# A change to a kernel

A Trainium2 kernel in raw Bass. Each change is traced through the code before it is run; then its result is given, and at the end why.

## The inputs

From the reference program:

~~~python
kernel_name = 'mk_vit_tower_postln_d1_tok_img1024_r4_00a3bc'
~~~

The reference program's inputs, by name, type and shape:

~~~text
x: float32 [64, 3, 96, 96]
L0_tok_W: float32 [256, 768]
L0_tok_b: float32 [256]
L0_tok_cls_token: float32 [1, 1, 256]
L0_tok_pos_embed: float32 [1, 37, 256]
L0_attn_Wq: float32 [256, 1024]
L0_attn_Wkv: float32 [256, 2048]
L0_attn_Wout: float32 [1024, 256]
L0_attn_b_out: float32 [256]
L0_attn_pos_emb: float32 [64, 64]
L0_ffn_router_w: float32 [256, 8]
L0_ffn_gate_w: float32 [8, 256, 256]
L0_ffn_up_w: float32 [8, 256, 256]
L0_ffn_down_w: float32 [8, 256, 256]
L0_ffn_shared_gate_w: float32 [256, 512]
L0_ffn_shared_up_w: float32 [256, 512]
L0_ffn_shared_down_w: float32 [512, 256]
~~~

## The kernel

This version passes the check below. Parts that the changes do not touch are left out, as marked.

~~~python
from contextlib import ExitStack
import concourse.bass as bass
from concourse import mybir
ALU = mybir.AluOpType
ACT = mybir.ActivationFunctionType
F32 = mybir.dt.float32
I16 = mybir.dt.int16
I32 = mybir.dt.int32
U32 = mybir.dt.uint32
BF16 = mybir.dt.bfloat16
AX_X = mybir.AxisListType.X
def vit_tower(nc, x, tok_w, tok_b, cls_token, pos_embed, wq, wkv, wout, b_out, cope_emb,
              router_w, gate_w, up_w, down_w, sh_gate_w, sh_up_w, sh_down_w, out):
    P = 128
    IMGS, CH, SIDE, _ = x.shape
    EMB, PD = tok_w.shape
# ... lines 17 to 19 left out
    KE = EMB // P
    KP = PD // P
    INNER = wq.shape[1]
    DH = cope_emb.shape[0]
    HEADS = INNER // DH
    FT = INNER // P
    NEXP, _, FF = gate_w.shape
    SH = sh_gate_w.shape[1] // FF
    FC = SH * KE
# ... lines 29 to 36 left out
    COLS = 2 * ROWS
    FEW = (TPG + LAST) * TOK
    SL = TOK + 2
    KW = ROWS + SL
    BH = 3
    SLOTS_H = 6 * BH
    SCALE = float(DH) ** -0.5
    RNE = 12582912.0
    RNE_EVEN = 25165824.0
    EPS = 1e-5
# ... lines 47 to 54 stand in the diff
    CHUNK = PER * P
    DONE = (G2 - 1) * COLS
    chunks = [(row, (P, P)) for row in range(0, DONE - CHUNK + 1, CHUNK)]
    chunks.append((DONE - DONE % CHUNK, (DONE % CHUNK // PER,) * PER))
    chunks.append((DONE, (ROWS, LAST * TOK)))
    NCH = len(chunks)
    NROW = PER * NCH
    NEW = NCH - 1
    FULL = NCH - 3
    FIRST = PER * NEW
    EARLY = PER * FULL
# ... lines 66 to 72 left out
    with ExitStack() as ctx:
        def sb(name, shape, dt=F32):
            return ctx.enter_context(nc.sbuf_tensor(name, shape, dt))
        def sem(name):
            return ctx.enter_context(nc.semaphore(name))
        tokT = sb("tokT", [P, KP, EMB])
        wq_sb = sb("wq_sb", [P, KE, INNER])
        wkv_sb = sb("wkv_sb", [P, KE, 2 * INNER])
        wout_sb = sb("wout_sb", [P, FT, EMB])
        gu_sb = sb("gu_sb", [P, NEXP, KE, 2, FF])
        down_sb = sb("down_sb", [P, NEXP, KE, EMB])
        sgu_sb = sb("sgu_sb", [P, SH, KE, 2, FF])
        sdown_sb = sb("sdown_sb", [P, FC, EMB])
        rw_sb = sb("rw_sb", [P, KE, NEXP])
        pe_nat = sb("pe_nat", [TOK + 3, EMB])
        posT = sb("posT", [P, KE, TOK + 3])
        cope_nat = sb("cope_nat", [P, DH])
        ident = sb("ident", [P, P])
# ... lines 91 to 108 left out
        v_sb = sb("v_sb", [P, 2, INNER])
        th = sb("th", [P, HEADS, TOK])
        simS = sb("simS", [P, 2, SLOTS_H, TOK])
        gate = sb("gate", [P, HEADS, SL])
# ... lines 113 to 127 left out
        oT = sb("oT", [P, FT, COLS])
        h1 = sb("h1", [P, 2, EMB])
# ... lines 130 to 134 left out
        def places(t, flat_as, size):
            flat = t[:].rearrange(flat_as)
            return [flat[:, n * size:(n + 1) * size] for n in range(flat.shape[1] // size)]
        kv_places = places(wkv_sb, "p k n -> p (k n)", PER * EMB)
        of_keys, of_values = kv_places[:2] + kv_places[4:6], kv_places[2:4] + kv_places[6:]
        rec_places = of_keys + places(wq_sb, "p k n -> p (k n)", PER * EMB) + of_values[:1]
        h1T_places = (places(tokT, "p c e -> p (c e)", KE * CHUNK) + places(patT, "p c n -> p (c n)", KE * CHUNK)
                      + of_values[1:] + places(kT, "p f a r -> p (f a r)", KE * CHUNK))
        y_places = (places(gu_sb, "p x k j f -> p (x k j f)", TOPK * PER * EMB)
                    + places(down_sb, "p x k e -> p (x k e)", TOPK * PER * EMB))
        assert len(kv_places) == 8 and len(rec_places) == NEW and len(h1T_places) >= NCH and len(y_places) >= NCH
        def rec(c, n):
            if c == NEW:
                return h1[:parts_of(c, n), n]
            return rec_places[c][:parts_of(c, n), n * EMB:(n + 1) * EMB]
        def both(c):
            return rec_places[c][:parts_of(c, 0), :PER * EMB].rearrange("p (n e) -> p n e", n=PER)
        def h1T(c):
            return h1T_places[c][:, :KE * CHUNK].rearrange("p (k w) -> p k w", k=KE)
        def y_of(c, j, n):
            at = (j * PER + n) * EMB
            return y_places[c][:parts_of(c, n), at:at + EMB]
        hidS = v_sb[:].rearrange("p b (f w) -> p b f w", f=FC)
        thS = qT[:].rearrange("p f r -> p (f r)")[:, :2 * CHUNK].rearrange("p (i w) -> p i w", i=2)
        sgS = nb[:].rearrange("p h a -> p (h a)")[:, :2 * CHUNK].rearrange("p (i w) -> p i w", i=2)
        def inside(t, flat_as, *shapes):
            flat, at, views = t[:].rearrange(flat_as), 0, []
            for shape in shapes:
# ... lines 163 to 165 left out
                views.append(flat[:, at:at + size].rearrange("p (a b) -> p a b", a=shape[0]))
                at += size
            assert at <= flat.shape[1]
            return views
        rlg, rexp, rsc, rw, one1, one2, chosen = inside(simS, "p i h a -> p (i h a)", *[(NROW, NEXP)] * 7)
        slot8, past = inside(qabs, "p h a -> p (h a)", (NROW, NEXP), (NTX, NEXP))
# ... lines 172 to 189 left out
        found = sb("found", [P, NT])
        tile_no = sb("tile_no", [P, NTX])
        cnt = sb("cnt", [P, 3, NEXP])
        tl = sb("tl", [P, NTX])
        names = sb("names", [P, NT // 4])
        tile_experts = sb("tile_experts", [P, NT // 4], I32)
        place_no = sb("place_no", [P, P])
        def whole_numbers(t, flat_as, *shape):
            flat = t[:].rearrange(flat_as).bitcast(BF16)
            size = shape[0] * shape[1] * shape[2]
            return flat[:, :size].rearrange("p (j t n) -> p j t n", j=shape[0], t=shape[1])
        place_hot = [whole_numbers(wout_sb, "p f e -> p (f e)", TOPK, EARLY, P),
                     whole_numbers(bit, "p i h a -> p (i h a)", TOPK, NROW - EARLY, P)]
        tile_hot = whole_numbers(oT, "p f r -> p (f r)", TOPK, NROW, 2 * NT)
        second = sb("second", [P, NT])
# ... lines 205 to 218 stand in the diff
        vec = sb("vec", [P, NCH, PER])
        neg_mean = sb("neg_mean", [P, NCH, PER])
        rsc2 = sb("rsc2", [P, NCH, PER])
        shift2 = sb("shift2", [P, NCH, PER])
        h_d = nc.dram_tensor("h_d", [G2, P, KE * COLS], F32, kind="Internal").ap()
        h1_d = nc.dram_tensor("h1_d", [REAL, EMB], F32, kind="Internal").ap()
        y_d = nc.dram_tensor("y_d", [TOPK * REAL, EMB], F32, kind="Internal").ap()
        S = ctx.enter_context(nc.psum_tensor("ps_S", [P, 6, 512], F32))
        E = S[:, 4:6]
        X = ctx.enter_context(nc.psum_tensor("ps_X", [P, 2, 512], F32))
# ... lines 229 to 303 left out
        lists_t = sem("lists_t")
# ... lines 305 to 308 left out
        tile_xt = sem("tile_xt")
        tile_xt_sb = sem("tile_xt_sb")
        tile_gu = sem("tile_gu")
        tile_tanh = sem("tile_tanh")
        tile_hid = sem("tile_hid")
# ... lines 314 to 337 left out
        def first(n):
            return isinstance(n, int) and n == 0
        x_rows = x.rearrange("b c (r i) w -> (b c r) (i w)", i=PATCH)
        out_rows = out.rearrange("b t e -> (b t) e")
        def images(p):
            return TPG + LAST if isinstance(p, int) and p == G2 - 1 else 2 * TPG
        def rows_of(g):
            return LAST * TOK if isinstance(g, int) and g == G - 1 else ROWS
        PACKED = DH + LAST * TOK
        def lanes(g):
            return PACKED if isinstance(g, int) and g == G - 1 else ROWS
# ... lines 349 to 360 left out
        def next_first(p):
            return isinstance(p, int) and p == 1
        def last(p):
            return isinstance(p, int) and p == G2 - 1
        def embedded(p, m):
            if isinstance(p, int) and p < 2:
                return X[:, m, :NPAT]
            return X[:, 0, m * NPAT:(m + 1) * NPAT]
# ... lines 369 to 372 left out
        KA_BANKS = [X[:, 0], S[:, 4], S[:, 5], X[:, 1]]
# ... lines 374 to 379 left out
        def across_in(c):
            if c == NEW:
                return X[:NEXP, 0, :width(c)]
            bank = (X[:NEXP, 1], S[:NEXP, 4], S[:NEXP, 5], S[:NEXP, 3])[c // 2] if c < FULL else S[:NEXP, 4]
# ... lines 384 to 387 left out
        def across(c):
            if c == NEW:
                return qT_flat[:NEXP, 6 * CHUNK:]
            flat, at = {0: (kT_flat, 4), 1: (qT_flat, 2)}[c // 4 % 2]
            at += 4 if c == FULL + 1 else c % 4
            return flat[:NEXP, at * CHUNK:at * CHUNK + CHUNK]
# ... lines 394 to 396 left out
        AT = {c: at for at, c in enumerate(ORDER)}
# ... lines 398 to 401 left out
        ROW_AT = {half: at for at, half in enumerate(row_order)}
# ... lines 403 to 409 left out
        ROUTED = X[:, 1]
        def turned_in(c):
            return X[:, 0] if c >= FULL else (S[:, 4], X[:, 0])[c % 2]
        def bank_of(c, f):
            if c == 0 and f == 2:
                return X[:, 0]
            if AT[c] < BEFORE:
                return (S[:, 0], S[:, 1], X[:, 1])[(AT[c] * FC + f) % 3]
            return S[:, f % 2]
        def out_banks(c):
            if AT[c] in (BEFORE - 1, BEFORE + 1, BEFORE + 4):
                return E
            return X if AT[c] == BEFORE + 2 else S[:, 2:4]
# ... lines 423 to 429 left out
        def _(sp):
# ... lines 431 to 458 left out
            sp.dma_start(wout_sb[:, :, :], wout.rearrange("(t p) n -> p t n", p=P)).then_inc(w_o, 16)
            load_x(2, XR)
            sp.dma_start(rw_sb[:, :, :], router_w.rearrange("(t p) e -> p t e", p=P)).then_inc(w_ffn, 16)
            for t in range(KE):
                rows = slice(P * t, P * t + P)
                for j, w in enumerate((sh_gate_w, sh_up_w)):
                    sp.dma_start(sgu_sb[:, :, t, j, :], w[rows, :].rearrange("p (s f) -> p s f", f=FF)
# ... lines 466 to 489 left out
            def load_rec(c):
# ... lines 491 to 493 left out
                sp.dma_start(rec_places[c][:parts, :PER * EMB],
# ... lines 495 to 515 left out
            for b in range(4):
                sp.wait_ge(tile_stored[b], 16 * (NT // 4))
            by_token = y_d.rearrange("(j n) e -> j n e", j=TOPK)
            for c in ORDER:
                row, parts = chunks[c][0], parts_of(c, 0)
                if c == NEW:
                    for n in range(PER):
                        parts = parts_of(c, n)
                        for p0, p1 in even(parts):
                            sp.dma_start(y_places[c][p0:p1, :TOPK * PER * EMB]
# ... lines 526 to 534 left out
            for c in ORDER:
# ... lines 536 to 544 left out
                for p0, p1 in even(parts):
                    sp.dma_start(out_rows[row + PER * p0:row + PER * p1, :].rearrange("(p n) e -> p (n e)", n=PER),
                                 y_places[c][p0:p1, :PER * EMB]).then_inc(stored, 16)
# ... lines 548 to 551 left out
        def _(pool):
            nc.gpsimd.memset(gate[:], 0.0).then_inc(zeroed, 1)
            nc.gpsimd.memset(scan_keep[:], 1.0).then_inc(consts, 1)
            nc.gpsimd.memset(ident[:], 1.0).then_inc(consts, 1)
# ... lines 556 to 608 left out
            nc.gpsimd.memset(xg[:], 0.0).then_inc(xg_zeroed, 1)
# ... lines 610 to 632 left out
            for t in range(NT):
                if t + 6 < NT:
                    pool.wait_ge(tile_gu, t + 3)
# ... lines 636 to 638 left out
            for c in ORDER:
# ... lines 640 to 647 left out
                nc.gpsimd.tensor_tensor(shift2[:parts, c, :per], neg_mean[:parts, c, :per], rsc2[:parts, c, :per],
                                        ALU.mult).then_inc(shift_ready, 1)
        @block.tensor
        def _(pe):
# ... lines 652 to 748 left out
            def turn_weights(g, ahead):
# ... lines 750 to 761 left out
                for j, s in enumerate(IN_TURN):
                    pe.wait_ge(attn_ready, g * 4 + j + 1)
                    for i in range(4):
                        mm = nc.tensor.transpose(S[:r, s, i * r:i * r + r], attn[:r, 4 * s + i], ident[:r, :r])
                    mm.then_inc(at_done, 1)
            def outputs(g, a):
                r = rows_of(g)
                for half in range(2):
                    pe.wait_ge(at_sb, g * 4 + 2 * half + 2)
                    for f in range(4 * half, 4 * half + 4):
                        for odd in range(2):
# ... lines 773 to 775 left out
                            mm = nc.tensor.matmul(S[odd * DH:odd * DH + DH, 4 + half, f % 4 * ROWS:f % 4 * ROWS + r],
                                                  v_sb[:r, a, h * DH:h * DH + DH], weights,
                                                  start=True, stop=True)
                    mm.then_inc(o_done, 1)
            def residual_half(p, bank, m):
                w = images(p) * TOK
                for f in range(FT):
                    mm = nc.tensor.matmul(bank[:, m * COLS:m * COLS + w], wout_sb[:, f, m * P:(m + 1) * P],
                                          oT[:, f, :w], start=(f == 0), stop=(f == FT - 1))
# ... lines 785 to 789 left out
            def by_tokens(p, bank):
                pe.wait_ge(res_ready, p * KE + KE)
                for a in range(2):
                    r = rows_of(p * 2 + a)
                    for m in range(KE):
                        mm = nc.tensor.transpose(bank[:r, a * EMB + m * P:a * EMB + (m + 1) * P],
                                                 resT[:, m, a * ROWS:a * ROWS + r], ident[:])
                mm.then_inc(tok_done, 1)
            def turn(c):
# ... lines 799 to 818 left out
                for k in range(KE):
                    for n in range(PER):
                        parts, at = parts_of(c, n), k * CHUNK + from_col(c, n)
                        mm = nc.tensor.transpose(bank[:, at:at + parts], rec(c, n)[:, k * P:(k + 1) * P],
                                                 ident[:parts, :parts])
# ... lines 824 to 836 left out
            def by_half(t0, t1):
                for t in range(t0, t1):
                    bank, col = logits_at(t)
                    row = from_col(t // PER, t % PER)
                    mm = nc.tensor.transpose(bank[:, col:col + NEXP], across(t // PER)[:, row:row + P],
                                             ident[:NEXP, :NEXP])
# ... lines 843 to 899 left out
            def pair(p, ahead, ahead2):
                if next_first(p):
                    pe.wait_ge(xt_sb, p * 3 + 6)
                else:
                    queries(p, ahead)
# ... lines 905 to 907 left out
                if ahead:
                    turn_weights(p * 2 - 1, True)
                    values(p, 1, 0)
                else:
                    values(p, 1, 0)
                    turn_weights(p * 2 - 1, True)
                    turn(0)
                values(p, 1, 1)
                if not ahead:
# ... lines 917 to 919 left out
                if ahead:
# ... lines 921 to 923 left out
                residual(p - 1, X[:, 1])
                if ahead:
                    keys(p + 1)
                else:
                    for c in range(1, FULL):
                        turn(c)
                turn_weights(p * 2, True)
                if ahead:
# ... lines 932 to 934 left out
                by_tokens(p - 1, X[:, 0])
                if ahead:
# ... lines 937 to 942 left out
                if not ahead:
# ... lines 944 to 955 left out
            def warm_up(n):
                for _ in range(n):
                    nc.tensor.matmul(S[:, 2], ones[:, :], gate[:].rearrange("p h t -> p (h t)")[:, :512],
                                     start=True, stop=True)
            def turn_tok(s):
                pe.wait_ge(w_tok[s], 16)
                for j in range(2):
                    for m in range(KE):
                        mm = nc.tensor.transpose(S[:, 3 + s, j * EMB + m * P:j * EMB + m * P + P],
                                                 w_nat[:, m, (2 * s + j) * P:(2 * s + j + 1) * P], ident[:])
                mm.then_inc(setup_t, 1)
            def embed_part(s):
                pe.wait_ge(setup_sb, s + 1)
                pt = patT[:, :, :].rearrange("p (h c) (b k r) -> p h c b k r", h=2, b=2 * TPG, k=CH)
                for m in range(KE):
                    for k in (2 * s, 2 * s + 1):
                        mm = nc.tensor.matmul(X[:, m, :NPAT], tokT[:, k, m * P:(m + 1) * P],
# ... lines 973 to 989 left out
            for m in range(KE):
                mm = nc.tensor.transpose(S[:, 1, m * n:(m + 1) * n], pe_nat[:, m * P:(m + 1) * P], ident[:n, :n])
# ... lines 992 to 1006 left out
            def shared_out(c):
# ... lines 1008 to 1016 left out
                elif AT[c] == BEFORE + 1:
                    pe.wait_ge(tile_y_sb, NT)
# ... lines 1019 to 1022 left out
                for n in range(PER):
                    parts, col = parts_of(c, n), from_col(c, n)
                    for f in range(FC):
                        mm = nc.tensor.matmul(out_banks(c)[:parts, n, :EMB], hidS[:, (AT[c] + 1) % 2, f, col:col + parts],
# ... lines 1027 to 1029 left out
            def lists_made():
                pe.wait_ge(places_hot, 2 * TOPK)
                pe.wait_ge(tiles_hot, TOPK)
                for t in range(NROW):
                    parts = parts_of(t // PER, t % PER)
                    b, at = (0, t) if t < EARLY else (1, t - EARLY)
                    for j in range(TOPK):
                        mm = nc.tensor.matmul(E[:, 1, :2 * NT], place_hot[b][:parts, j, at], tile_hot[:parts, j, t],
                                              start=(t == 0 and j == 0), stop=(t == NROW - 1 and j == TOPK - 1))
                mm.then_inc(lists_t, 1)
# ... lines 1040 to 1051 left out
            turn(FULL)
            shared_hidden(1, 1, 2)
            turn(FULL + 1)
            shared_hidden(1, 2, 4)
            turn(NEW)
# ... lines 1057 to 1063 left out
            rank(1, EARLY, NROW)
            shared_out(1)
            for c in range(3, FULL - 3):
                shared_hidden(c)
                shared_out(c - 1)
            shared_hidden(NEW, 0, 2)
            lists_made()
            shared_hidden(NEW, 2, 4)
# ... lines 1072 to 1077 stand in the diff
            def experts(four):
                named = nc.tensor.value_load(tile_experts[0:1, bass.ds(four, 1)], min_val=0,
                                             max_val=NEXP ** AT_ONCE - 1)
                of = []
# ... lines 1082 to 1104 stand in the diff
                                          start=(k == 0), stop=(k == KE - 1))
                mm.then_inc(tile_y, 1)
            pe.wait_ge(w_exp, N_W_EXP)
            pe.wait_ge(tiles_named, 1)
            pe.wait_ge(ids_ready, 2)
            transpose_x(0, 0, 0)
            shared_out(NEW)
            transpose_x(1, 0, 1)
# ... lines 1113 to 1126 stand in the diff
                if AT[c] > BEFORE:
                    shared_out(c - 1)
            shared_out(ORDER[-1])
        @block.scalar
        def _(act):
            patch_banks = [S[:, 1], S[:, 2], S[:, 0]]
            second_banks = [S[:, 4], S[:, 5], S[:, 0]]
            q_banks = [S[:, 3], S[:, 0], S[:, 4], S[:, 5]]
            k_banks = [X[:, 0], S[:, 4], S[:, 5], S[:, 4]]
            def patches(p):
                for j, bank in enumerate(second_banks if next_first(p) else patch_banks):
                    act.wait_ge(xt_done, p * 3 + j + 1)
                    nc.scalar.copy(patT[:, 4 * j:4 * j + 4], bank[:, :4 * XR].rearrange("p (c n) -> p c n", n=XR)
                                   ).then_inc(xt_sb, 1)
            def queries(p, s):
                act.wait_ge(q_done, p * 4 + s + 1)
                n = images(p)
                nc.scalar.copy(qT[:, 2 * s:2 * s + 2].rearrange("p f (b t) -> p f b t", t=TOK)[:, :, :n, 1:],
                               of_patches(q_banks[s])[:, :, :n]).then_inc(q_sb, 1)
            def keys(p, s):
                act.wait_ge(k_done, p * 4 + s + 1)
                nc.scalar.copy(kT[:, 2 * s:2 * s + 2, :, :ROWS].rearrange("p f a (b t) -> p (f a) b t", t=TOK)[:, :, :, 1:],
                               k_banks[s][:, :2 * NPAT].rearrange("p (c b t) -> p c b t", c=4, b=TPG)).then_inc(k_sb, 1)
            def score(p, a):
# ... lines 1151 to 1156 left out
                if rows_of(g) < ROWS:
                    nc.scalar.copy(own_place(a, 0, PACKED)[:, :BH], own_scores(0, 0, PACKED)[:, :BH]
                                   ).then_inc(sim_sb, 2)
                    return
                nc.scalar.copy(own_place(a, 0, ROWS), own_scores(2, 0, ROWS)).then_inc(sim_part, 1)
                act.wait_ge(sim_part, g * 2 + 1)
                nc.scalar.copy(own_place(a, 0, 2 * TOK), own_scores(1, 0, 2 * TOK)).then_inc(sim_part, 1)
                act.wait_ge(sim_part, g * 2 + 2)
                nc.scalar.copy(own_place(a, 0, TOK), own_scores(0, 0, TOK)).then_inc(sim_sb, 2)
            def tables_out(p, a):
# ... lines 1167 to 1170 left out
                nc.scalar.copy(table[:r, a, :banks * BH].rearrange("p (k h) t -> p k h t", h=BH),
                               S[:r, :banks, :BH * KW].rearrange("p k (h c) -> p k h c", h=BH)[:, :, :, ROWS:]
                               ).then_inc(table_sb, 1)
            def gates(p, a):
# ... lines 1175 to 1180 left out
                nc.scalar.activation(gate[:r, :n, 1:1 + TOK], th[:r, :n], ACT.Copy, bias=0.5, scale=-0.5
# ... lines 1182 to 1188 left out
            def values(p, a, s):
                act.wait_ge(v_done, p * 4 + 2 * a + s + 1)
                r = rows_of(p * 2 + a)
                nc.scalar.copy(v_sb[:r, a, 512 * s:512 * s + 512], X[:r, 1 - s]
                               ).then_inc(v_ready, 1)
            def weights(g):
                for j, s in enumerate(IN_TURN):
                    act.wait_ge(at_done, g * 4 + j + 1)
                    nc.scalar.copy(attnT[:ROWS, 4 * s:4 * s + 4, :ROWS],
                                   S[:ROWS, s, :4 * ROWS].rearrange("p (h r) -> p h r", h=4)
                                   ).then_inc(at_sb, 1)
            def packed_weights(j):
                r = rows_of(G - 1)
                act.wait_ge(at_done, 4 * (G - 1) + 2 * j + 2)
                nc.scalar.copy(attnT[:r, 4 * j:4 * j + 4, :PACKED],
                               S[:r, 2 + j, :4 * PACKED].rearrange("p (h r) -> p h r", h=4)
                               ).then_inc(at_sb, 2)
            def outputs(g, a):
                r = rows_of(g)
                for half in range(2):
                    act.wait_ge(o_done, g * 2 + half + 1)
                    nc.scalar.copy(oT[:, 4 * half:4 * half + 4, a * ROWS:a * ROWS + r],
# ... lines 1211 to 1217 left out
            def turn(c):
                act.wait_ge(h1t_done, c + 1)
                nc.scalar.copy(h1T(c)[:, :, :width(c)],
                               turned_in(c).rearrange("p (k w) -> p k w", k=KE)[:, :, :width(c)]).then_inc(h1t_sb, 1)
            def logits_out(c):
                act.wait_ge(across_done, FULL + 2 if c == FULL else c + 1)
                nc.scalar.copy(across(c)[:, :width(c)], across_in(c)).then_inc(across_sb, 1)
            def two_logits_out(c):
                act.wait_ge(across_done, c + 2)
                bank = (X[:NEXP, 1], S[:NEXP, 4], S[:NEXP, 5])[c // 2]
                flat, at = (kT_flat, 4 + c) if c < 4 else (qT_flat, c - 2)
                nc.scalar.copy(flat[:NEXP, at * CHUNK:(at + 2) * CHUNK], bank).then_inc(across_sb, 1)
            def regroup(p):
                act.wait_ge(x_in, p * 16 + 16)
                act.wait_ge(xt_done, p * 3)
                nc.scalar.copy(xp_sb[:, :, :].rearrange("p r (i w) -> p r i w", w=PATCH),
                               x_sb[:, :].rearrange("p (i r w) -> p r i w", r=NPH, w=PATCH)).then_inc(xp_ready, 1)
            def first_pair():
                for s in range(4):
                    act.wait_ge(ka_done, s + 1)
                    nc.scalar.copy(kT[:, 2 * s:2 * s + 2, 0, :ROWS], of_group(KA_BANKS[s])).then_inc(ka_sb, 1)
                for s in range(4):
                    act.wait_ge(qa_done, s + 1)
                    nc.scalar.copy(qT[:, 2 * s:2 * s + 2, :ROWS], of_group(QA_BANKS[s])).then_inc(qa_sb, 1)
# ... lines 1242 to 1245 left out
                for s in range(4):
                    act.wait_ge(k_done, s + 1)
                    nc.scalar.copy(kT[:, 2 * s:2 * s + 2, 1, :ROWS], of_group(KB_BANKS[s])).then_inc(k_sb, 1)
# ... lines 1249 to 1251 left out
                for s in range(4):
                    act.wait_ge(q_done, s + 1)
                    nc.scalar.copy(qT[:, 2 * s:2 * s + 2, ROWS:], of_group(QB_BANKS[s])).then_inc(q_sb, 1)
# ... lines 1255 to 1268 left out
            def pair(p, ahead, ahead2):
# ... lines 1270 to 1277 left out
                if ahead:
# ... lines 1279 to 1281 left out
                if not ahead:
# ... lines 1283 to 1286 left out
                if not ahead:
                    turn(0)
# ... lines 1289 to 1296 left out
                if ahead:
                    for s in range(4):
                        keys(p + 1, s)
                else:
                    for c in range(1, FULL):
                        turn(c)
# ... lines 1303 to 1314 left out
            nc.scalar.copy(mx[:], gate[:, :, 0])
# ... lines 1316 to 1326 left out
            def shared_tanh(c, f):
                at, bank = AT[c] * FC + f, bank_of(c, f)
                act.wait_ge(sh_gu, at + 1)
                if at >= 2:
                    act.wait_ge(sh_hid, at - 1)
                if c >= LATE:
                    nc.scalar.activation(thS[:, f % 2, :width(c)], bank[:, :width(c)], ACT.Silu).then_inc(sh_tanh, 1)
# ... lines 1334 to 1348 left out
            turn(FULL)
            shared_tanh(1, 1)
            turn(FULL + 1)
            for f in range(2, FC):
                shared_tanh(1, f)
            turn(NEW)
            for c in range(FULL, NCH):
                logits_out(c)
            shared_tanh(2, 0)
            router_exp(1, EARLY, NROW)
            for f in range(1, FC):
                shared_tanh(2, f)
# ... lines 1361 to 1373 stand in the diff
                of = []
# ... lines 1375 to 1391 stand in the diff
            for t in range(2):
# ... lines 1393 to 1410 stand in the diff
                act.wait_ge(mean2, ROW_AT[half] + 1)
                nc.scalar.activation(y_of(c, 1, n), rec(c, n), ACT.Square, bias=neg_mean[:parts, c, n:n + 1],
                                     accum_out=squares[:parts, c, n:n + 1]).then_inc(var2, 1)
            def normed(c):
                act.wait_ge(shift_ready, AT[c] + 1)
                for n in range(PER):
                    parts = parts_of(c, n)
# ... lines 1418 to 1437 left out
        def _(dve):
# ... lines 1439 to 1453 left out
            def embed(p):
                if not first(p):
                    dve.wait_ge(h_saved, p * 16)
                for m in range(KE):
                    if isinstance(p, int) and p < 2:
# ... lines 1459 to 1468 left out
            def cope(g, a, part):
# ... lines 1470 to 1472 left out
                if part == 1:
                    dve.wait_ge(gate_ready, g + 1)
                    A.did(V.tensor_tensor_scan(flat(u, r)[:, ::-1], flat(scan_keep, r)[:, ::-1],
                                               flat(gate, r)[:, ::-1], 0.0, ALU.mult, ALU.add))
# ... lines 1477 to 1500 left out
                if part == 6:
# ... lines 1502 to 1506 left out
                    A.did(V.tensor_tensor(nb[:r, :hd], qabs[:r, :hd], nb[:r, :hd], ALU.mult))
                    A.settle(g)
                    V.tensor_tensor(looked, looked, centre, ALU.add).then_inc(table_read, 1)
                if part == 7:
                    dve.wait_ge(table_read, g + 1)
                    A.did(V.scalar_tensor_tensor(looked, by_side(simS[:, a], r), SCALE, looked, ALU.mult, ALU.add))
# ... lines 1513 to 1518 left out
            def packed_norm(g):
# ... lines 1520 to 1526 left out
                for j in range(2):
                    of = slice(4 * j, 4 * j + 4)
                    V.tensor_tensor(attn[:r, of, 0], ex[:r, of], rden[:r, of].unsqueeze(2).to_broadcast([r, 4, TOK]),
                                    ALU.mult).then_inc(attn_ready, 2)
            def softmax_norm(g):
# ... lines 1532 to 1537 left out
                N.did(V.tensor_tensor(rdo[:r], rden[:r].unsqueeze(2).to_broadcast([r, HEADS, TPG]),
                                      own_f[:r].unsqueeze(1).to_broadcast([r, HEADS, TPG]), ALU.mult))
# ... lines 1540 to 1543 left out
                for s in IN_TURN:
                    of = slice(4 * s, 4 * s + 4)
                    V.tensor_tensor(attn[:r, of], ex[:r, of].unsqueeze(2).to_broadcast(by_head),
                                    rdo[:r, of].unsqueeze(3).to_broadcast(by_head), ALU.mult
                                    ).then_inc(attn_ready, 1)
                N.end()
            def tables_out(g):
                dve.wait_ge(sim_done, g + 1)
                if first(g) or isinstance(g, int) and g == G - 2:
# ... lines 1553 to 1564 left out
            def norm1(p, bank, part):
                rows = [rows_of(p * 2 + a) for a in range(2)]
                if part == 0:
                    dve.wait_ge(tok_done, p + 1)
                    for a, r in enumerate(rows):
                        M.did(V.bn_stats(st1[:r, a], bank[:r, a * EMB:(a + 1) * EMB]))
# ... lines 1571 to 1576 left out
                if part == 1:
# ... lines 1578 to 1580 left out
                    for a, r in enumerate(rows):
                        V.tensor_scalar(h1[:r, a], bank[:r, a * EMB:(a + 1) * EMB], mv1[:r, a, 0:1], rs1[:r, a:a + 1],
                                        ALU.subtract, ALU.mult).then_inc(h1_ready, 1)
                    M.end()
            def pair(p, ahead):
# ... lines 1586 to 1590 left out
                for part in range(1, 8):
                    cope(ga, 0, part)
                    if ahead and part == 7:
                        embed(p + 1)
                if not ahead:
                    residual(p - 1, X[:, 1])
                softmax_norm(ga)
                if not ahead:
                    for part in range(1, 8):
                        cope(gb, 1, part)
                        if part == 2:
                            norm1(p - 1, X[:, 0], 0)
                        if part == 3:
                            norm1(p - 1, X[:, 0], 1)
                    return
                if before:
                    residual(p - 1, X[:, 1])
                for part in range(1, 6):
                    cope(gb, 1, part)
                if before:
                    norm1(p - 1, X[:, 0], 0)
                cope(gb, 1, 6)
                if before:
                    norm1(p - 1, X[:, 0], 1)
# ... lines 1615 to 1650 left out
            def choose(b, t0, t1):
# ... lines 1652 to 1666 left out
                R.did(V.tensor_tensor(rsc[:, of], rexp[:, of], rinv[:, of].unsqueeze(2).to_broadcast(by), ALU.mult))
                R.settle(0)
                best_first = low_first[:].unsqueeze(1).to_broadcast(by)
                for j, one in enumerate((one1, one2)):
# ... lines 1671 to 1675 left out
                    R.did(V.tensor_tensor(rw[:, of], rw[:, of], best_first, ALU.mult))
# ... lines 1677 to 1682 left out
                    if j == 0:
                        R.did(V.scalar_tensor_tensor(rsc[:, of], one[:, of], -2.0, rsc[:, of], ALU.mult, ALU.add))
                        R.settle(0)
                if b == 1:
                    of_some = slice(FIRST - PER, t1)
                    mask = valid[:, of_some].unsqueeze(2).to_broadcast([P, 2 * PER, NEXP])
                    for one in (one1, one2):
                        R.did(V.tensor_tensor(one[:, of_some], one[:, of_some], mask, ALU.mult))
                    R.settle(0)
                V.tensor_tensor(chosen[:, of], one1[:, of], one2[:, of], ALU.add).then_inc(chosen_ready, 1)
            def slots(b, t0, t1):
# ... lines 1694 to 1702 left out
                R.did(V.tensor_tensor_scan(through[:].rearrange("p e t -> p (e t)"),
                                           keep[:].rearrange("p e t -> p (e t)"),
                                           total[:].rearrange("p e t -> p (e t)"), 0.0, ALU.mult, ALU.add))
# ... lines 1706 to 1717 left out
                for one, product in ((one1, rw), (one2, rsc)):
                    R.did(V.tensor_tensor(product[:, of], one[:, of], slot8[:, of], ALU.mult))
# ... lines 1720 to 1723 left out
                R.did(V.tensor_scalar(of_tile[:, :, of], slotf[:, :, of], -(P - 1) / 2, 1.0 / P, ALU.add, ALU.mult))
# ... lines 1725 to 1727 left out
                R.did(V.scalar_tensor_tensor(in_tile[:, :, of], of_tile[:, :, of], -float(P), slotf[:, :, of],
                                             ALU.mult, ALU.add))
# ... lines 1730 to 1735 left out
            def ids_apart():
                R.did(V.tensor_scalar(id_left[:], ids_f[:], -1.0, float(TOPK * REAL), ALU.mult, ALU.add))
                R.settle(0)
                R.did(V.tensor_scalar(id_hi[:], id_left[:], -31.5, 1.0 / 64, ALU.add, ALU.mult))
# ... lines 1740 to 1742 left out
                R.did(V.scalar_tensor_tensor(id_lo[:], id_hi[:], -64.0, id_left[:], ALU.mult, ALU.add))
                R.settle(0)
            def tile_of_each():
                by = [P, NROW, NEXP]
                first_tile = cnt[:, 2].unsqueeze(1).to_broadcast(by)
                for one, product in ((one1, rw), (one2, rsc)):
                    R.did(V.tensor_tensor(product[:], one[:], first_tile, ALU.mult))
# ... lines 1750 to 1755 left out
            def ids_by_tile(j):
                by_tile = [P, NROW, NT]
                is_tile, hi = tile_hot[:, j, :, NT:], tile_hot[:, j, :, :NT]
                R.did(V.tensor_tensor(is_tile, tile_no[:, :NT].unsqueeze(1).to_broadcast(by_tile),
                                      of_tile[:, j].unsqueeze(2).to_broadcast(by_tile), ALU.is_equal))
                R.settle(0)
                R.did(V.tensor_tensor(hi, is_tile, id_hi[:, j].unsqueeze(2).to_broadcast(by_tile), ALU.mult))
                R.settle(0)
                V.tensor_tensor(is_tile, is_tile, id_lo[:, j].unsqueeze(2).to_broadcast(by_tile), ALU.mult
                                ).then_inc(tiles_hot, 1)
            H = Steps(dve_shared, 0)
            def shared(c, f):
# ... lines 1768 to 1772 left out
                if c >= LATE:
                    V.tensor_tensor(to, thS[:, i, :w], bank[:, CHUNK:CHUNK + w], ALU.mult).then_inc(sh_hid, 1)
                    return
                H.did(V.scalar_tensor_tensor(sgS[:, i, :w], thS[:, i, :w], 1.0, bank[:, :w], ALU.add, ALU.mult))
                H.settle(0)
                V.scalar_tensor_tensor(to, sgS[:, i, :w], 0.5, bank[:, CHUNK:CHUNK + w], ALU.mult, ALU.mult
                                       ).then_inc(sh_hid, 1)
            def shared_sum(c):
                dve.wait_ge(sh_down, AT[c] + 1)
                if c < NEW:
                    V.tensor_tensor(both(c), out_banks(c)[:parts_of(c, 0), :, :EMB], both(c), ALU.add).then_inc(sh_rec, 1)
                    return
                dve.wait_ge(h1_stored, 16 * (G2 + 1))
                for n in range(PER):
                    mm = V.tensor_tensor(rec(c, n), out_banks(c)[:parts_of(c, n), n, :EMB], rec(c, n), ALU.add)
                mm.then_inc(sh_rec, 1)
            W = Steps(dve_tab, 0)
            def tiles():
                tiles_of, through, one8 = cnt[:, 0], cnt[:, 1], cnt[:, 2]
                W.did(V.tensor_scalar(tiles_of, counts[:], (P - 1) / 2, 1.0 / P, ALU.add, ALU.mult))
# ... lines 1793 to 1796 left out
                W.did(V.tensor_tensor_scan(through, one8, tiles_of, 0.0, ALU.mult, ALU.add))
                W.settle(0)
                by_tile = [P, NTX, NEXP]
# ... lines 1800 to 1807 left out
            def tile_names():
                W.settle(0)
                of_place = [tl[:, n:n + NTX - AT_ONCE + 1:4] for n in range(AT_ONCE)]
                W.did(V.tensor_copy(names[:], of_place[-1]))
                for n in range(AT_ONCE - 2, -1, -1):
                    W.settle(0)
                    W.did(V.scalar_tensor_tensor(names[:], names[:], float(NEXP), of_place[n], ALU.mult, ALU.add))
# ... lines 1815 to 1818 left out
            def split_ids():
                dve.wait_ge(lists_t, 1)
                V.tensor_scalar(second[:], E[:, 1, :NT], -64.0, None, ALU.mult).then_inc(ids_split, 1)
                dve.wait_ge(ids_split, 1)
                V.tensor_tensor(found[:], second[:], E[:, 1, NT:2 * NT], ALU.subtract).then_inc(ids_split, 1)
                dve.wait_ge(ids_split, 2)
                V.tensor_scalar(second[:], found[:], float(REAL - TOPK * REAL), -float(REAL), ALU.is_ge, ALU.mult
# ... lines 1826 to 1866 left out
                        ids_by_tile(f - 2)
                shared_sum(c - 1)
            for f in range(2):
                shared(NEW, f)
            tile_names()
            split_ids()
            for f in range(2, FC):
# ... lines 1874 to 1882 stand in the diff
                dve.wait_ge(tile_y, t + 1)
# ... lines 1884 to 1898 stand in the diff
                c, n = divmod(half, PER)
                parts, r = parts_of(c, n), rec(c, n)
                if n == 0:
                    dve.wait_ge(sh_rec, AT[c] + 1)
                    dve.wait_ge(y_in[c], 16 * pieces_of(c))
                L.did(V.scalar_tensor_tensor(r, y_of(c, 0, n), top[:parts, 0, half:half + 1], r, ALU.mult, ALU.add))
                L.settle(0)
                L.did(V.scalar_tensor_tensor(r, y_of(c, 1, n), top[:parts, 1, half:half + 1], r, ALU.mult, ALU.add,
                                             accum_out=total2[:parts, c, n:n + 1]))
                L.settle(0)
                V.tensor_scalar(neg_mean[:parts, c, n:n + 1], total2[:parts, c, n:n + 1], -1.0 / EMB, None, ALU.mult
                                ).then_inc(mean2, 1)
            def routed_terms(half):
# ... lines 1912 to 1915 left out
                for j in range(TOPK):
                    L.did(V.scalar_tensor_tensor(r, y_of(c, j, n), top[:parts, j, half:half + 1], r, ALU.mult, ALU.add))
                    L.settle(0)
            def shared_term(half):
# ... lines 1920 to 1922 left out
                L.did(V.scalar_tensor_tensor(r, out_banks(c)[:parts, n, :EMB], 1.0, r, ALU.mult, ALU.add,
                                             accum_out=total2[:parts, c, n:n + 1]))
                L.settle(0)
                V.tensor_scalar(neg_mean[:parts, c, n:n + 1], total2[:parts, c, n:n + 1], -1.0 / EMB, None, ALU.mult
# ... lines 1927 to 1963 left out
~~~

## The check

Each version is built for the chip and then run in the instruction-level simulator with its race detector on. The run must end, and the outputs must be finite and agree with the reference within bounds. A version can fail by a data race, a semaphore race, a deadlock, NaN or inf, wrong values, a read of memory that it has not written, or a refusal by the build. The simulator fills memory that was never written with NaN and refuses most reads of bytes that still belong to an earlier tile.

## Change 1, to the kernel above

~~~diff
--- before.py
+++ after.py
@@ -47,8 +47,8 @@
     SHIFTS = [32, 16, 8, 4, 2]
     REAL = IMGS * TOK
     NT = (TOPK * REAL - NEXP) // P + NEXP
-    AT_ONCE = 7
-    NTX = NT + AT_ONCE - 4
+    AT_ONCE = 4
+    NTX = NT
     assert NT % 4 == 0 and NEXP == 8 and G % 2 == 0 and G2 > 4
     assert TOK + 1 < 64 and FF == 256 and EMB == 256 and ROWS <= P and XR <= P
     PER = 2
@@ -205,14 +205,13 @@
         ids_x = sb("ids_x", [P, NT], U32)
         ids_y = sb("ids_y", [P, NT], U32)
         spare = attnT[:].rearrange("p h r -> p (h r)")
-        xgT = spare[:, :4 * P].rearrange("p (i k r) -> p i k r", i=2, k=KE)
+        xgT = oT[:].rearrange("p f r -> p (f r)")[:, :4 * EMB].rearrange("p (b k r) -> p b k r", b=4, k=KE)
         YB = 4
-        y_sb = spare[:, 4 * P:4 * P + YB * EMB].rearrange("p (i e) -> p i e", i=YB)
+        y_sb = spare[:, :YB * EMB].rearrange("p (i e) -> p i e", i=YB)
         xg = attn[:].rearrange("p h b j -> p (h b j)")[:, :4 * EMB].rearrange("p (b e) -> p b e", b=4)
-        thg = gate[:].rearrange("p h a -> p (h a)")[:, :2 * FF].rearrange("p (i f) -> p i f", i=2)
-        sg = u[:].rearrange("p h a -> p (h a)")[:, :2 * FF].rearrange("p (i f) -> p i f", i=2)
+        thg = places(gate, "p h a -> p (h a)", FF)[:2] + places(u, "p h a -> p (h a)", FF)[:2]
         hid = q[:].rearrange("p h a -> p (h a)")[:, :2 * FF].rearrange("p (i f) -> p i f", i=2)
-        held = v_sb[:].rearrange("p i (k j f) -> p i k j f", k=KE, j=2)
+        held = places(v_sb, "p i n -> p (i n)", KE * 2 * FF) + places(wout_sb, "p f e -> p (f e)", KE * 2 * FF)
         res_flat = resT[:].rearrange("p m r -> p (m r)")
         total2 = res_flat[:, :NCH * PER].rearrange("p (c n) -> p c n", c=NCH)
         squares = res_flat[:, NCH * PER:2 * NCH * PER].rearrange("p (c n) -> p c n", c=NCH)
@@ -1072,6 +1071,8 @@
             shared_out(FULL - 4)
             def transpose_x(t, turn, b):
                 pe.wait_ge(tile_x[b], turn * 16 + 16)
+                if not isinstance(t, int) or t >= 2:
+                    pe.wait_ge(tile_xt_sb, t - 1)
                 for k in range(KE):
                     mm = nc.tensor.transpose(X[:, b % 2, k * P:(k + 1) * P], xg[:, b, k * P:(k + 1) * P], ident[:])
                 mm.then_inc(tile_xt, 1)
@@ -1082,23 +1083,24 @@
                 for n in range(4):
                     of.append(nc.tensor.snap(named >> (3 * n) & (NEXP - 1)))
                 return of
-            def gate_up_tile(t, i):
+            def gate_up_tile(t, b):
                 pe.wait_ge(tile_xt_sb, t + 1)
                 pe.wait_ge(tile_held, t + 1)
+                w = held[b].rearrange("p (k j f) -> p k j f", k=KE, j=2)
                 for j in range(2):
                     for f in range(KE):
                         for k in range(KE):
-                            mm = nc.tensor.matmul(S[:, i, j * FF + f * P:j * FF + f * P + P],
-                                                  held[:, i, k, j, f * P:f * P + P], xgT[:, i, k],
+                            mm = nc.tensor.matmul(S[:, b, j * FF + f * P:j * FF + f * P + P],
+                                                  w[:, k, j, f * P:f * P + P], xgT[:, b, k],
                                                   start=(k == 0), stop=(k == KE - 1))
                 mm.then_inc(tile_gu, 1)
             def tile(turn, b, ahead, e):
                 t, i = turn * 4 + b, b % 2
-                if ahead >= 3:
-                    transpose_x(t + 3, turn + (b + 3) // 4, (b + 3) % 4)
+                if ahead >= 4:
+                    transpose_x(t + 4, turn + 1, b)
+                if ahead >= 2:
+                    gate_up_tile(t + 2, (b + 2) % 4)
                 pe.wait_ge(tile_hid, t + 1)
-                if ahead >= 2:
-                    gate_up_tile(t + 2, i)
                 for k in range(KE):
                     mm = nc.tensor.matmul(E[:, i, :EMB], hid[:, i, k * P:(k + 1) * P],
                                           down_sb[:, bass.ds(e, 1), k].rearrange("p o f -> p (o f)"),
@@ -1113,14 +1115,15 @@
             gate_up_tile(0, 0)
             transpose_x(2, 0, 2)
             gate_up_tile(1, 1)
+            transpose_x(3, 0, 3)
             pe.wait_ge(sh_rec, BEFORE)
             with pe.Fori(0, NT // 4 - 1) as four:
                 of = experts(four)
                 for b in range(4):
-                    tile(four, b, 3, of[b])
+                    tile(four, b, 4, of[b])
             of = experts(NT // 4 - 1)
             for b in range(4):
-                tile(NT // 4 - 1, b, min(3, 3 - b), of[b])
+                tile(NT // 4 - 1, b, 3 - b, of[b])
             pe.wait_ge(tile_hid, NT)
             for c in ORDER[BEFORE:]:
                 shared_hidden(c)
@@ -1361,13 +1364,13 @@
             for c in ORDER[3:BEFORE]:
                 for f in range(FC):
                     shared_tanh(c, f)
-            def x_in_sbuf(t, i):
+            def x_in_sbuf(t, b):
                 act.wait_ge(tile_xt, t + 1)
-                nc.scalar.copy(xgT[:, i], X[:, i, :EMB].rearrange("p (k r) -> p k r", k=KE)
+                nc.scalar.copy(xgT[:, b], X[:, b % 2, :EMB].rearrange("p (k r) -> p k r", k=KE)
                                ).then_inc(tile_xt_sb, 1)
-            def tanh_tile(t, i):
+            def tanh_tile(t, b):
                 act.wait_ge(tile_gu, t + 1)
-                nc.scalar.activation(thg[:, i], S[:, i, :FF], ACT.Silu).then_inc(tile_tanh, 1)
+                nc.scalar.activation(thg[b], S[:, b, :FF], ACT.Silu).then_inc(tile_tanh, 1)
             def experts(four):
                 named = nc.scalar.value_load(tile_experts[0:1, bass.ds(four, 1)], min_val=0,
                                              max_val=NEXP ** AT_ONCE - 1)
@@ -1375,17 +1378,17 @@
                 for n in range(AT_ONCE):
                     of.append(nc.scalar.snap(named >> (3 * n) & (NEXP - 1)))
                 return of
-            def hold(t, i, e):
-                if not isinstance(t, int) or t >= 2:
-                    act.wait_ge(tile_gu, t - 1)
-                nc.scalar.copy(held[:, i].rearrange("p k j f -> p (k j f)"),
+            def hold(t, b, e):
+                if not isinstance(t, int) or t >= 4:
+                    act.wait_ge(tile_gu, t - 3)
+                nc.scalar.copy(held[b],
                                gu_sb[:, bass.ds(e, 1)].rearrange("p o k j f -> p (o k j f)")).then_inc(tile_held, 1)
-            def tile(t, i, ahead, e_ahead):
-                if ahead >= 3:
-                    hold(t + 3, 1 - i, e_ahead)
-                    x_in_sbuf(t + 3, 1 - i)
+            def tile(t, b, ahead, e_ahead):
+                if ahead >= 4:
+                    hold(t + 4, b, e_ahead)
+                    x_in_sbuf(t + 4, b)
                 if ahead >= 2:
-                    tanh_tile(t + 2, i)
+                    tanh_tile(t + 2, (b + 2) % 4)
             act.wait_ge(w_exp, N_W_EXP)
             act.wait_ge(tiles_named, 1)
             of = experts(0)
@@ -1393,18 +1396,19 @@
                 act.wait_ge(sh_down, BEFORE - 1 + t)
                 hold(t, t, of[t])
                 x_in_sbuf(t, t)
-            hold(2, 0, of[2])
+            act.wait_ge(lists_t, 1)
+            hold(2, 2, of[2])
             tanh_tile(0, 0)
-            x_in_sbuf(2, 0)
+            x_in_sbuf(2, 2)
+            hold(3, 3, of[3])
             tanh_tile(1, 1)
+            x_in_sbuf(3, 3)
             with act.Fori(0, NT // 4 - 1) as four:
-                of = experts(four)
+                of = experts(four + 1)
                 for b in range(4):
-                    tile(four * 4 + b, b % 2, 3, of[b + 3])
-            of = experts(NT // 4 - 1)
+                    tile(four * 4 + b, b, 4, of[b])
             for b in range(4):
-                t = NT - 4 + b
-                tile(t, t % 2, min(3, NT - 1 - t), of[b + 3])
+                tile(NT - 4 + b, b, 3 - b, None)
             def spread(half):
                 c, n = divmod(half, PER)
                 parts = parts_of(c, n)
@@ -1874,9 +1878,9 @@
                 shared(NEW, f)
             shared_sum(FULL - 4)
             shared_sum(NEW)
-            def hidden_tile(t, i):
+            def hidden_tile(t, b):
                 dve.wait_ge(tile_tanh, t + 1)
-                V.tensor_tensor(hid[:, i], thg[:, i], S[:, i, FF:], ALU.mult).then_inc(tile_hid, 1)
+                V.tensor_tensor(hid[:, b % 2], thg[b], S[:, b, FF:], ALU.mult).then_inc(tile_hid, 1)
             def y_tile(t, turn, b):
                 if turn is not None:
                     dve.wait_ge(tile_stored[b], turn * 16)
@@ -1884,15 +1888,15 @@
                 V.tensor_copy(y_sb[:, b], E[:, b % 2, :EMB]).then_inc(tile_y_sb, 1)
             hidden_tile(0, 0)
             for t in range(4):
-                hidden_tile(t + 1, (t + 1) % 2)
+                hidden_tile(t + 1, (t + 1) % 4)
                 y_tile(t, None, t)
             with dve.Fori(1, NT // 4 - 1) as four:
                 for b in range(4):
-                    hidden_tile(four * 4 + b + 1, (b + 1) % 2)
+                    hidden_tile(four * 4 + b + 1, (b + 1) % 4)
                     y_tile(four * 4 + b, four, b)
             for t in range(NT - 4, NT):
                 if t + 1 < NT:
-                    hidden_tile(t + 1, (t + 1) % 2)
+                    hidden_tile(t + 1, (t + 1) % 4)
                 y_tile(t, NT // 4 - 1, t % 4)
             L = Steps(dve_last, 0)
             def last_row(half):
~~~

### Trace

1. The hunks in order.
- Constants: `AT_ONCE` 7 to 4, `NTX` to `NT`; touches `tl`, `tile_no`, `past` and packed `names`.
- Buffers: `xgT` moves from `attnT` to `oT` with 4 slots; `y_sb` moves to the start of `attnT`; `thg` becomes 4 pieces in `gate` and `u`; `sg` goes; `held` becomes 4 pieces in `v_sb` and `wout_sb`.
- PE: `transpose_x` gains a `tile_xt_sb` wait; `gate_up_tile` uses banks S0..S3; transposes run 4 ahead, gate/up comes before the `tile_hid` wait, and the prologue gains `transpose_x(3, 0, 3)`.
- ACT: slots modulo 4, `hold` waits `tile_gu` four tiles back, a `lists_t` wait, `experts(four + 1)`.
- DVE: slots modulo 4 for `thg` and S, `hid` still modulo 2.

2. Names. `tl[:, n:n + NTX - AT_ONCE + 1:4]` is now n : n+NT-3 : 4. For NT = 44 that is n : n+41 : 4, eleven entries, equal to NT // 4; n = 3 ends at 44, in bounds. Packing starts with `of_place[-1]` (n = 3) and folds in n = 2, 1, 0 at base 8, so expert n is at bits 3n. Both readers extract only n = 0..3, and 8**4 - 1 bounds it. ACT formerly needed b+3 up to 6; it now indexes `of[b]`, b ≤ 3, from the next group's name. `experts(four + 1)` for `four` in 0..NT//4-2 reaches NT//4-1, the last name.

3. Shapes. KE = 2, so KE*2*FF = 1024. `held[0:2]` come from `v_sb` (2*INNER), the same halves as the old `held[:, i]`. `wout_sb` holds FT*EMB = INNER*2 elements per partition, because EMB = 2P. The old `hold` copy of KE*2*FF elements of `gu_sb` into each half of `v_sb` forces INNER = 1024, so both have 2048 and two pieces each. `gate` and `u` each held 2*FF before, so two FF pieces exist in each. `xgT` needs 1024 of `oT`'s 8*COLS; ROWS would have to be under 64 for that not to fit, but the score code copies `2 * TOK` inside ROWS and `SHIFTS` starts at 32. The instructions on `held`, `thg` and `xgT` have fp32 SBUF or PSUM operands on PE, ACT and DVE; none is on GpSimd.

4. Is `wout_sb` still being read as `place_hot[0]` when `hold(2, 2, ...)` writes it? `lists_made` reads it on PE and its last matmul does `mm.then_inc(lists_t, 1)`. ACT does `act.wait_ge(lists_t, 1)` before `hold(2, 2, of[2])`, and `hold(3, 3, ...)` follows on ACT. The Trainium skill's TensorE page states that matmuls complete in program order, so this increment covers all earlier ones. Closed.

5. Is `oT` still being read as `tile_hot` when `x_in_sbuf(0, 0)` writes? That copy waits `tile_xt` ≥ 1, raised by a transpose issued on PE after `lists_made`. The same in-order completion covers it; the DVE writers precede through `tiles_hot`. Closed.

6. `y_sb` at `attnT` 0..1024 lies inside the old 0..1536 range. The old `xgT` piece there no longer exists, so the two do not overlap. Any further view of `attnT` or `u` in the left-out lines is not shown. For `u`, the first write is `tanh_tile(2, 2)`, after `gate_up_tile(2, 2)`, which is after PE's `wait_ge(sh_rec, BEFORE)`; that trails the DVE routing work and `split_ids`.

7. PSUM X. Tiles 0 and 1 use X0 and X1 as before. Could `transpose_x(2)` overwrite X0 too early? It waits `tile_xt_sb` ≥ 1, the copy of tile 0; `transpose_x(3)` waits ≥ 2. In tile t the transpose of t+4 waits ≥ t+3, the copy of t+2, the previous holder of the bank. Closed.

8. PSUM S2 and S3, new for gate/up. `shared_out(FULL - 4)` may have used `S[:, 2:4]`. First gate/up write there is tile 0's `gate_up_tile(2, 2)`, after `pe.wait_ge(sh_rec, BEFORE)`, which counts the DVE sums that read those banks. S0 and S1 for tiles 0 and 1 are used as before.

9. Reuse of S[b] now that gate/up precedes the hidden wait. In tile t, `gate_up_tile(t + 2)` writes S[(t+2)%4], last read by hidden t-2. Tile t-1 on PE already waited `tile_hid` ≥ t, which covers hidden t-1. Example t = 6: tile 8 writes S0, last held tile 4; PE has waited `tile_hid` ≥ 6. The tanh read precedes hidden through `tile_tanh`. Closed with one tile spare.

10. `thg[b]`: `tanh_tile(t + 2)` waits `tile_gu` ≥ t+3. That gate/up was issued after `tile_hid` ≥ t, so hidden t-2 has read the slot. `xgT[b]` and `held[b]`: `hold(t + 4)` waits `tile_gu` ≥ t+1, so gate/up t has finished reading both; `x_in_sbuf(t + 4)` follows on ACT after that wait. For tile 4 the wait is 1, for tile 5 it is 2: correct.

11. `hid[b % 2]`: before hidden t+1, DVE ran `y_tile(t - 1)`, which waits for `tile_y` of t-1, the last reader. `E[:, i]`: PE's `tile_hid` ≥ t+1 follows `y_tile(t - 2)` on DVE. The E use of `shared_out(NEW)` is covered by `sh_rec`.

12. Deadlock in the prologue? PE: transpose 0, 1, gate/up 0, transpose 2, gate/up 1, transpose 3. ACT: hold/x 0, hold/x 1, hold 2, tanh 0, x 2, hold 3, tanh 1, x 3. Gate/up 0 needs x 0; transpose 2 needs x 0; tanh 0 needs gate/up 0; x 2 needs transpose 2; tanh 1 needs gate/up 1; x 3 needs transpose 3, which needs x 1. No cycle.

13. Steady trip t = 4. PE: transpose 8 needs copy 6, done in ACT's tile 2. Gate/up 6 needs copy 6 and held 6. ACT: hold 8 needs gate/up 4 (PE tile 2); x 8 needs transpose 8; tanh 6 needs gate/up 6. PE then waits hidden 4, whose tanh was in ACT tile 2. No cycle.

14. Does the gather reach four ahead? Pool waits `tile_gu` ≥ t+3 when `t + 6 < NT`, which fits a gather of t+6 into the `xg` slot of t+2. Transpose t+4 then needs Pool trip t-2, `tile_gu` ≥ t+1, and Pool's earlier y stores up to t-3; PE finished these by tile t-2. The first gathers and the body lines are left out. Slots 4 and 5 can only need tiles 0 and 1 consumed, which the prologue does. The wait `(turn + 1) * 16 + 16` is the right count for the next turn on `tile_x[b]`.

15. Ends. PE's final group has ahead 3, 2, 1, 0: gate/up NT-2 and NT-1, no transposes; the loop reached transpose NT-1. ACT's final group does tanh NT-2 and NT-1. DVE indices agree modulo 4. The later shared part keeps `pe.wait_ge(tile_hid, NT)`, which frees S0..S3 before `bank_of` and `out_banks` use them.

16. No fault appears. The riskiest new accesses are `hold(2, 2, ...)` over `place_hot`, closed by `act.wait_ge(lists_t, 1)`, and the early gate/up into S, closed by the previous tile's `tile_hid` wait. What remains is unseen aliases and the unseen gather prologue. The forecast is a pass.

Verdict before the run: it passes the check (chance of passing: 84 in 100).

### Result

The version passed the check. It also gave the right result on a Trainium2 chip.

## Why change 1 passed

A near version failed with a data race:

~~~text
PsumBankConflict: PSUM bank conflict (core 0): PE WRITE(ps_X) and the earlier Activation READ(ps_X) both use PSUM bank 6, partitions 0-31, and nothing orders them: the earlier instruction is Activation instruction #550 and engine PE is only synchronized with Activation instructions through #547.
Prior Instruction I-3578 : ACT TensorCopy wait:S[tile_xt]>=3 out=[dt.float32@oT_set+512:[[1776, 128], [1, 256]]] in=[dt.float32@ps_X_set+256:[[1024, 128], [1, 256]]]  update:S[tile_xt_sb]++1
[cut]
~~~

From that version to this one:

~~~diff
--- before.py
+++ after.py
@@ -1072,7 +1072,8 @@
             def transpose_x(t, turn, b):
                 pe.wait_ge(tile_x[b], turn * 16 + 16)
+                if not isinstance(t, int) or t >= 2:
+                    pe.wait_ge(tile_xt_sb, t - 1)
                 for k in range(KE):
-                    at = b // 2 * EMB + k * P
-                    mm = nc.tensor.transpose(X[:, b % 2, at:at + P], xg[:, b, k * P:(k + 1) * P], ident[:])
+                    mm = nc.tensor.transpose(X[:, b % 2, k * P:(k + 1) * P], xg[:, b, k * P:(k + 1) * P], ident[:])
                 mm.then_inc(tile_xt, 1)
             def experts(four):
@@ -1366,6 +1367,5 @@
             def x_in_sbuf(t, b):
                 act.wait_ge(tile_xt, t + 1)
-                at = b // 2 * EMB
-                nc.scalar.copy(xgT[:, b], X[:, b % 2, at:at + EMB].rearrange("p (k r) -> p k r", k=KE)
+                nc.scalar.copy(xgT[:, b], X[:, b % 2, :EMB].rearrange("p (k r) -> p k r", k=KE)
                                ).then_inc(tile_xt_sb, 1)
             def tanh_tile(t, b):
~~~

The change is most exposed in bank X0. The transposes of tiles 0, 2 and 4 all write it, and ACT copies each result out. The running distance is now four tiles, so `transpose_x(4)` is issued in PE's tile 0, ahead of `gate_up_tile(2, 2)`, which waits for the copy of tile 2. The line that keeps it right is `pe.wait_ge(tile_xt_sb, t - 1)`. For t = 4 it demands 3, and the third increment is the copy of tile 2.

The near version lacked that line and put tiles b = 2 and 3 in the upper half of each bank, `at = b // 2 * EMB`. The message names ACT's copy with `wait:S[tile_xt]>=3`, input `ps_X_set+256`, output `oT_set+512`: tile 2, in the upper half of bank 6. The PE write is not named; it is likely `transpose_x(4)`, since `transpose_x(3)` goes to X1. Counting ACT's operations back from #550 (x2, tanh 0, hold 2, x1), #547 is likely the copy of tile 1, which PE had waited for in `gate_up_tile(1, 1)`.

The deciding rule is in the message and in the Trainium skill's PSUM page: two engines conflict on one bank and quadrant, disjoint columns included. Separate halves therefore do not replace the wait.

The trace in hindsight. The forecast was right. Step 7 decided it: transpose t+4 waits for `tile_xt_sb` ≥ t+3, the copy of t+2, which is the order the near version lacked. The message settles the size doubt of step 3: a row of `oT` is 1776 elements, and `xgT` needs 1024. The pass settles, for the simulator, the unseen aliases of step 6 and the gather prologue of step 14, both of which rested on left-out lines. The chip run shows a right result there as well. Step 16 ranked `hold(2, 2, ...)` and the early gate/up as riskiest; the near version broke at the transposes instead, a place step 7 had already closed.

To carry over. When a pipeline runs further ahead through the same PSUM banks, check that the producer waits for the copy-out of each bank's previous holder before it writes. Putting the two tiles in different columns of one bank does not remove the need for that wait.
